# A change to a kernel

A Trainium2 kernel in raw Bass. Each change is traced through the code before it is run; then its result is given, and at the end why.

## The inputs

From the reference program:

~~~python
kernel_name = 'mk_decoder_preln_d1_seqx_r4_77c778'
~~~

The reference program's inputs, by name, type and shape:

~~~text
x: float32 [2, 1024, 256]
ctx_1024: float32 [2, 154, 256]
L0_attn_Wq: float32 [256, 256]
L0_attn_bq: float32 [256]
L0_attn_Wk: float32 [256, 256]
L0_attn_bk: float32 [256]
L0_attn_Wv: float32 [256, 256]
L0_attn_bv: float32 [256]
L0_xattn_g1: float32 [256]
L0_xattn_b1: float32 [256]
L0_xattn_g2: float32 [256]
L0_xattn_b2: float32 [256]
L0_xattn_Wq: float32 [256, 512]
L0_xattn_Wkv: float32 [256, 1024]
L0_xattn_Wout: float32 [512, 256]
L0_xattn_bout: float32 [256]
L0_ffn_Wr: float32 [256, 8]
L0_ffn_br: float32 [8]
L0_ffn_W1: float32 [8, 256, 256]
L0_ffn_b1: float32 [8, 256]
L0_ffn_W2: float32 [8, 256, 256]
L0_ffn_b2: float32 [8, 256]
~~~

## The kernel

This version passes the check below. Parts that the changes do not touch are left out, as marked.

~~~python
from contextlib import ExitStack
import concourse.bass as bass
from concourse import mybir
ALU = mybir.AluOpType
ACT = mybir.ActivationFunctionType
AX = mybir.AxisListType.X
F32 = mybir.dt.float32
F32R = mybir.dt.float32r
BF16 = mybir.dt.bfloat16
I32 = mybir.dt.int32
P = 128
B, S, D = 2, 1024, 256
M = 154
CT = 77
H, DH = 8, 64
E = 8
KB = D // P
TB = S // P
T = B * TB
N = B * S
CAP = N // E
REM = M - P
HG = 4
RK = HG * REM
NBLK = H + H // HG
HM = H * M
REC = D + 4
EPS = 1e-5
FAR = 4096.0
SIMG = [(0, 3), (3, 6), (6, 8)]
SLAB = 212800
OUT_SPLIT = 6
def at(off, n):
    return slice(off, off + n) if isinstance(off, int) else bass.ds(off, n)
def batch_of(t):
    return t // TB if isinstance(t, int) else (t >> 3).with_bounds(min_val=0, max_val=B - 1)
def known_zero(t):
    return isinstance(t, int) and t == 0
def build(nc, x, ctx_in, Wq, bq, Wk, bk, Wv, bv, g1, b1, g2, b2, WqX, Wkv, Wout, bout, Wr, br, W1, fb1, W2, fb2, out):
    X = x.rearrange("b (t p) d -> p (b t) d", p=P)
    OUT = out.rearrange("b s d -> (b s) d")
    slots = nc.dram_tensor("slots", [N, REC], F32)
    def row(v):
        return v.rearrange("(a n) -> a n", a=1)
    sizes = {F32: 4, F32R: 4, I32: 4, BF16: 2}
    with ExitStack() as whole:
        def sem(ctx, name):
            return ctx.enter_context(nc.semaphore(name))
        slab = whole.enter_context(nc.sbuf_tensor("slab", [P, SLAB], mybir.dt.uint8))
        origin = nc.sbuf_base - SLAB
        def lay(start, things):
            made = []
            for name, shape, dt in things:
                n = sizes[dt]
                for k in shape[1:]:
                    n *= k
                start = (start + 31) // 32 * 32
                made.append(nc.alloc_sbuf_tensor_at(name, shape, dt, offset=origin + start))
                start += n
            assert start <= SLAB, (start, SLAB)
            return made, start
        ps = whole.enter_context(nc.psum_tensor("ps", [P, 8, 512], F32))
# ... lines 63 to 68 left out
        KW_AT = end = (end + 31) // 32 * 32
        (KWh, KWl), end = lay(end, [(f"KW{s}", [P, B * KB * HM], F32R) for s in "hl"])
        VW_AT = end
        (VWh, VWl), end = lay(end, [(f"VW{s}", [P, B * NBLK * D], F32R) for s in "hl"])
        XR_AT = end
        (xr,), end = lay(end, [("xr", [P, T * D], F32)])
        XT_AT = end
        (xhTh, xhTl), end = lay(end, [(f"xhT{s}", [P, B * KB * S], F32R) for s in "hl"])
        V_AT = end
        (Vh, Vl), TEMP = lay(end, [(f"V{s}", [P, T * D], F32R) for s in "hl"])
        xr3 = xr[:].rearrange("p (t c) -> p t c", c=D)
        ROW = 4 * D
# ... lines 81 to 105 left out
        with ExitStack() as ph:
# ... lines 107 to 110 left out
            Q = {n: sem(ph, "a_" + n) for n in names}
# ... lines 112 to 127 left out
            VWG = [(0, 2), (1, 3), (4, 6), (5, 7)]
# ... lines 129 to 195 left out
                def rstd(c):
                    pool.wait_ge(Q["xvar"], 2 * c + 2)
                    g.tensor_tensor(xrs[:, 4 * c:4 * c + 4], xmv[:, 4 * c:4 * c + 4, 1], mhalf[:], ALU.pow).then_inc(Q["xrstd"], 1)
                    pool.wait_ge(Q["xrstd"], c + 1)
                def split_lo(n):
                    hi, raw, lo = splits[n][1:]
                    pool.wait_ge(Q["split_hi"], n + 1)
                    g.tensor_tensor(lo, raw, hi.bitcast(F32), ALU.subtract).then_inc(Q["split_done"], 1)
                def values_of_rest():
                    pool.wait_ge(Q["rem_zero"], 2)
                    pool.wait_ge(Q["unit_lo"], number[("kv", 7)] + 1)
                    made = 0
                    for src, dst in ((vTh, vremh), (vTl, vreml)):
                        for h in range(HG):
                            r, c = slice(64 * (h % 2), 64 * (h % 2) + 64), REM * h
                            g.tensor_copy(dst[r, :, h // 2:4:2, c:c + REM],
                                          src[r, h // 2:4:2, :].rearrange("p j (b m) -> p b j m", b=B)[:, :, :, P:M].bitcast(F32)).then_inc(Q["rem_done"], 1)
                            made += 1
                            pool.wait_ge(Q["rem_done"], made)
                def add_bv(c):
                    if c == 0:
                        pool.wait_ge(Q["bv_ld"], 16)
                    pool.wait_ge(Q["xh_done"], 4 * c + 4)
                    xc = xr3[:, 4 * c:4 * c + 4, :]
                    g.tensor_tensor(xc, xc, bvb[:].rearrange("p (a d) -> p a d", a=1).broadcast_to([P, 4, D]), ALU.add).then_inc(Q["bv_done"], 1)
# ... lines 221 to 248 left out
                def split_high(n):
                    ld, hi, raw = splits[n][:3]
                    act.wait_ge(Q[ld], 16)
                    a(hi, raw, ACT.Copy).then_inc(Q["split_hi"], 1)
# ... lines 253 to 283 left out
            def _(dve):
                v = nc.vector
                def x_stats(tiles):
                    for t in tiles:
# ... lines 288 to 291 left out
                        if t % 4 == 3:
# ... lines 293 to 295 left out
                            dve.wait_ge(Q["xstat"], 8 * c + 8)
                            v.tensor_scalar(xmv[:, 4 * c:t + 1, 1], xmv[:, 4 * c:t + 1, 1], EPS, None, ALU.add).then_inc(Q["xvar"], 1)
                            v.tensor_scalar(xnm[:, 4 * c:t + 1], xmv[:, 4 * c:t + 1, 0], -1.0, None, ALU.mult).then_inc(Q["xvar"], 1)
                def unit_low(q):
                    dve.wait_ge(Q["unit_hi"], number[q] + 1)
                    src, hi, lo = pieces(q)
                    v.tensor_tensor(lo, src, hi.bitcast(F32), ALU.subtract).then_inc(Q["unit_lo"], 1)
# ... lines 303 to 308 left out
                dve.wait_ge(Q["cstat"], 8)
                v.tensor_scalar(cmv[:, :, 1], cmv[:, :, 1], EPS, None, ALU.add).then_inc(Q["cvar"], 1)
                x_stats(range(4))
                unit_low(("at", 0))
                unit_low(("at", 1))
                dve.wait_ge(Q["crstd"], 1)
                for a in range(4):
                    v.tensor_scalar(ctx_n[:, a, :], ctx_n[:, a, :], cmv[:, a, 0:1], crs[:, a:a + 1],
                                    ALU.subtract, ALU.mult).then_inc(Q["cz"], 1)
                dve.wait_ge(Q["bias_ld"], 32)
                for n, (w, bias, to) in enumerate(((wqr[:, 0, :], bkb, wqbk[:, 0:1]), (wqr[:, 1, :], bkb, wqbk[:, 1:2]),
                                                   (wkr[:, 0, :], bqb, cb[:, 0:1]), (wkr[:, 1, :], bqb, cb[:, 1:2]),
                                                   (bqb[:], bkb, qk[:]))):
                    v.tensor_tensor_reduce(prod[:, n, :], w, bias[:], 1.0, 0.0, ALU.mult, ALU.add, to).then_inc(Q["dots_done"], 1)
                dve.wait_ge(Q["dots_done"], 5)
                for q in items:
# ... lines 325 to 343 left out
                    elif kind == "V":
                        dve.wait_ge(Q["v_hi"], t + 1)
                        c = slice(t * D, (t + 1) * D)
                        v.tensor_tensor(Vl[:, c], ps[:, 2 + t % 2, 0:D], Vh[:, c].bitcast(F32), ALU.subtract)
                        v.tensor_tensor(u[:, t:t + 1], ps[:, 2 + t % 2, D:D + 1], qk[:], ALU.add).then_inc(Q["v_lo"], 1)
                    else:
                        unit_low(q)
            @block.tensor
            def _(pe):
                def product(o, a, b, first=True, last=True):
                    nc.tensor.matmul(o, a[0], b[0], start=first, stop=False)
                    nc.tensor.matmul(o, a[0], b[1], start=False, stop=False)
                    return nc.tensor.matmul(o, a[1], b[0], start=False, stop=last)
# ... lines 357 to 416 left out
                for q in items:
                    t = q[1]
                    if q[0] == "T":
# ... lines 420 to 422 left out
                        for k in range(KB):
                            last = nc.tensor.transpose(ps[:, t % 2, k * P:(k + 1) * P], xh[:, t % 2, k * P:(k + 1) * P], ident[:])
                        last.then_inc(Q["xt_mm"], 1)
                    elif q[0] == "V":
                        pe.wait_ge(Q["xt_lo"], t + 1)
# ... lines 428 to 436 left out
                    else:
                        unit(q)
        def keep_warm(n):
            for _ in range(n):
                nc.tensor.matmul(ps[:, 0, 0:P], ones[:], ones[:], start=True, stop=True)
        PSC = D ** -0.5
        P2SC = DH ** -0.5
        with ExitStack() as ph:
# ... lines 445 to 486 left out
            Q = {n: sem(ph, n) for n in names}
            holes = [KW_AT, KW_AT + 4 * B * KB * HM, VW_AT, VW_AT + 4 * B * NBLK * D,
                     XT_AT, XT_AT + 4 * B * KB * S, V_AT, V_AT + 4 * T * D]
            W = {}
# ... lines 491 to 499 left out
            SPLIT = {T - 1: (4, 0), T: (3, 0), T + 1: (3, 2), T + 2: (2, 2)}
# ... lines 501 to 512 left out
            def rec_of(t):
                return rec_last if isinstance(t, int) and t == T - 1 else rec
            def idx_of(t):
                return idx_last if isinstance(t, int) and t == T - 1 else idx
            def p2_of(t):
                return (P2z, P2rz) if isinstance(t, int) and t == T - 1 else (P2, P2r)
            def p2t_of(t):
                return (P2Thz, P2Tlz) if isinstance(t, int) and t == T - 1 else (P2Th, P2Tl)
            def piece(i, part):
                e, n = order[i]
                return W[n, part, e // (E // 2)][:, e % (E // 2), :]
            block = ph.enter_context(nc.Block())
            BIG = ps[:].rearrange("p b n -> p (b n)")
            def bank(i):
                return ps[:, i, :]
            def out_bank(t):
                return bank(6 if isinstance(t, int) and t == T - 1 else 3)
            def z3_bank(t):
                return bank(5 if isinstance(t, int) and t == T - 1 else 4)
            def score_bank(t):
                return 6 if isinstance(t, int) and t == 1 else 1
            def r3_of(t):
                return r3s[t - (T - 4) if isinstance(t, int) and t > T - 4 else 0]
            LOOP = (5, T - 1)
            def slots_of(eng, slot, first):
                for s in range(first, LOOP[0]):
                    slot(s, s % 2)
                with eng.Fori(*LOOP, 2) as s:
                    slot(s, 1)
                    slot(s + 1, 0)
                slot(LOOP[1], 1)
            def pairs(t):
                return t // 2 + 1 if isinstance(t, int) else (t >> 1) + 1
            def live(t):
                return not isinstance(t, int) or 0 <= t < T
# ... lines 548 to 554 left out
                def rows_out(t):
                    sp.wait_ge(Q["rec_x"], t + 1)
                    sp.dma_start(OUT[at(t * P, P), :], rec_of(t)[:, 0:D]).then_inc(Q["x2_out"], 16)
# ... lines 558 to 570 left out
            def _(pe):
                def mm(o, a, b, first=False, last=False):
                    return nc.tensor.matmul(o, a, b, start=first, stop=last)
                def product(o, a, b, first=True, last=True):
                    mm(o, a[0], b[0], first)
                    mm(o, a[0], b[1])
                    return mm(o, a[1], b[0], False, last)
                def project(t):
                    if not isinstance(t, int) or t >= 2:
                        pe.wait_ge(Q["tp_lo"], 2 * (t - 1))
                    t_even = t if isinstance(t, int) else t.with_bounds(min_val=LOOP[0] + 1, max_val=T - 2)
                    for k in range(KB):
                        for d in range(KB):
                            o = at(batch_of(t) * ((KB - 1) * S) + d * S + t_even * P, 2 * P)
                            last = product(bank(4)[:, k * 2 * P:(k + 1) * 2 * P], (Ah[:, d, k * P:(k + 1) * P], Al[:, d, k * P:(k + 1) * P]),
                                           (xhTh[:, o], xhTl[:, o]), d == 0, d == KB - 1)
                    last.then_inc(Q["g_mm"], 1)
                def p_turn(t):
                    pe.wait_ge(Q["p_done"], t + 1)
                    if isinstance(t, int) and t + 1 >= T:
                        pe.wait_ge(Q["g_lo"], T // 2)
                    else:
                        pe.wait_ge(Q["g_lo"], pairs(t + 1))
                    if not isinstance(t, int) or t >= 3:
                        pe.wait_ge(Q["x2_done"], t - 2)
                    for n in range(TB):
                        last = nc.tensor.transpose(BIG[:, (3 * 4 + n) * P:(3 * 4 + n + 1) * P], Pr[:, n * P:(n + 1) * P], ident[:])
                        if n % 4 == 3:
                            last.then_inc(Q["tp_mm"], 1)
                def p2_turn(t):
                    pe.wait_ge(Q["x1_done"], T if isinstance(t, int) and t + 2 > T else t + 2)
                    pe.wait_ge(Q["p_done"], T if isinstance(t, int) and t + 3 > T else t + 3)
                    for n in range(NBLK):
                        if n % 4 == 0:
                            pe.wait_ge(Q["p2_done"], 3 * t + n // 4 + 1)
                        if n < H:
                            src, rows = p2_of(t)[0][:, n * M:n * M + P], P
                        else:
                            h = (n - H) * HG
                            src = p2_of(t)[1][:, h:h + HG, :].rearrange("p h m -> p (h m)")
                            rows = RK
                        last = nc.tensor.transpose(BIG[0:rows, n * P:(n + 1) * P], src, ident[:])
                        if n % 4 == 3 or n == NBLK - 1:
                            last.then_inc(Q["t2_mm"], 1)
                def sim(t):
                    pe.wait_ge(Q["xn_lo"], t + 1)
                    b = batch_of(t)
                    for g in range(3):
                        if g == 2 and (not isinstance(t, int) or t >= 3):
# ... lines 620 to 628 left out
                def z3_turn(t):
                    pe.wait_ge(Q["z3_done"], t + 1)
                    pe.wait_ge(Q["tp_lo"], 2 * T if isinstance(t, int) and t + 4 > T else 2 * (t + 4))
                    for k in range(KB):
                        d = slice(k * P, (k + 1) * P)
                        last = nc.tensor.transpose(z3_bank(t)[:, d], z3[:, d], ident[:])
                    last.then_inc(Q["zt3_mm"], 1)
                def pv(t):
                    b = batch_of(t)
                    for n in range(TB):
                        if n % 4 == 0:
                            pe.wait_ge(Q["tp_lo"], 2 * t + n // 4 + 1)
                        if n == 0 and (not isinstance(t, int) or t >= 2):
                            pe.wait_ge(Q["t2_lo"], 3 * (t - 1) - 2)
                        c = slice(n * P, (n + 1) * P)
                        o = at((b * TB + n) * D, D)
                        last = product(bank(0)[:, 0:D], (PTh[:, c], PTl[:, c]), (Vh[:, o], Vl[:, o]), n == 0, n == TB - 1)
                    last.then_inc(Q["pv_mm"], 1)
                def logits(t):
                    if known_zero(t):
                        pe.wait_ge(Q["par_ld"], 80)
                    pe.wait_ge(Q["zt3_sb"], t + 1)
                    for k in range(KB):
                        last = mm(z3_bank(t)[:, 0:E], z3T[:, k * P:(k + 1) * P], wr[:, k, :], k == 0, k == KB - 1)
                    last.then_inc(Q["lg_mm"], 1)
                def scores(t, odd):
                    pe.wait_ge(Q["g_lo"], pairs(t))
                    if not isinstance(t, int) or t >= 3:
                        pe.wait_ge(Q["t2_lo"], 3 * (t - 2) if not isinstance(t, int) or t - 2 <= T else 3 * T)
                    b = batch_of(t)
                    c = slice(odd * P, (odd + 1) * P)
                    for h in range(2):
                        for k in range(KB):
                            o = at((b * KB + k) * S + h * 512, 512)
                            last = product(bank(score_bank(t) + h), (GTh[:, k, c], GTl[:, k, c]), (xhTh[:, o], xhTl[:, o]), k == 0, k == KB - 1)
                    last.then_inc(Q["s_mm"], 1)
                def count(t, sim_tile):
                    pe.wait_ge(Q["oh_done"], t + 1)
                    pe.wait_ge(Q["exp2"], 3 * T if isinstance(sim_tile, int) and sim_tile >= T else 3 * sim_tile + 3)
                    mm(bank(7)[:, 0:E], tri[:], oh[:], True, False)
                    mm(bank(7)[:, 0:E], ones[:], racc[:], False, True).then_inc(Q["cnt_mm"], 1)
                def outp(t, blocks):
                    b = batch_of(t)
                    o_bank = out_bank(t)
                    p2h, p2l = p2t_of(t)
                    for n in blocks:
                        if n == 0:
                            pe.wait_ge(Q["tp_lo"], 2 * T if isinstance(t, int) and t + 3 > T else 2 * (t + 3))
                        if n % 4 == 0:
                            pe.wait_ge(Q["t2_lo"], 3 * t + n // 4 + 1)
                        rows = P if n < H else RK
                        c = slice(n * P, (n + 1) * P)
                        o = at((b * NBLK + n) * D, D)
                        last = product(o_bank[:, 0:D], (p2h[0:rows, c], p2l[0:rows, c]), (VWh[0:rows, o], VWl[0:rows, o]),
                                       n == 0, n == NBLK - 1)
                    if NBLK - 1 in blocks:
                        last.then_inc(Q["out_mm"], 1)
                def z_turn(t):
                    pe.wait_ge(Q["zn_done"], t + 1)
                    if not known_zero(t):
                        pe.wait_ge(Q["exp2"], 3 * (t - 1) + 1)
                    for k in range(KB):
                        d = slice(k * P, (k + 1) * P)
                        last = nc.tensor.transpose(bank(5)[:, d], zn[:, d], ident[:])
                    last.then_inc(Q["zt_mm"], 1)
# ... lines 694 to 728 left out
                pv(1)
                sim(0)
                scores(2, 0)
                z_turn(1)
                slots_of(pe, slot, 3)
                p2_turn(T - 3)
                p_turn(T - 1)
                sim(T - 2)
                z3_turn(T - 4)
                pv(T - 1)
                logits(T - 4)
                outp(T - 3, range(NBLK))
                z_turn(T - 1)
                count(T - 4, T - 2)
                sim(T - 1)
                p2_turn(T - 2)
                z3_turn(T - 3)
                logits(T - 3)
                count(T - 3, T - 1)
                outp(T - 2, range(4))
                p2_turn(T - 1)
                outp(T - 2, range(4, NBLK))
                outp(T - 1, range(NBLK))
                z3_turn(T - 2)
                logits(T - 2)
                z3_turn(T - 1)
                logits(T - 1)
                count(T - 2, T)
                count(T - 1, T)
                keep_warm(40)
            @block.scalar
            def _(act):
                a = nc.scalar.activation
                def p_hi(t):
                    for h in range(2):
                        act.wait_ge(Q["tp_mm"], 2 * t + h + 1)
                        a(PTh[:, h * 512:(h + 1) * 512], bank(3 + h), ACT.Copy).then_inc(Q["tp_hi"], 1)
                def p2_hi(t):
                    for g in range(3):
                        act.wait_ge(Q["t2_mm"], 3 * t + g + 1)
                        rows, n = (P, 512) if g < 2 else (RK, 256)
                        a(p2t_of(t)[0][0:rows, g * 512:g * 512 + n], bank(g)[0:rows, 0:n], ACT.Copy).then_inc(Q["t2_hi"], 1)
                def exp2(t):
                    for g in range(3):
                        act.wait_ge(Q["nb2_done"], 3 * t + g + 1)
                        for n in range(*SIMG[g]):
                            o = (n - SIMG[g][0]) * M
                            last = a(p2_of(t)[0][:, n * M:(n + 1) * M], bank(5 + g)[:, o:o + M], ACT.Exp, bias=nb2[:, n:n + 1], scale=P2SC,
                                     accum_out=ss2[:, n:n + 1])
                        last.then_inc(Q["exp2"], 1)
                def record(t):
                    if not known_zero(t) and rec_of(t) is rec:
                        act.wait_ge(Q["scattered"], 16 * t)
                        act.wait_ge(Q["x2_out"], 16 * t)
                    act.wait_ge(Q["mv3_done"], t + 1)
                    a(rec_of(t)[:, 0:D + 1], x2s[:, 0:D + 1], ACT.Copy).then_inc(Q["rec_x"], 1)
                def gate(t):
                    act.wait_ge(Q["nmx3_done"], t + 1)
                    if not known_zero(t):
                        act.wait_ge(Q["gate_done"], t)
                    a(e8, lg, ACT.Exp, bias=nmx3, scale=1.0, accum_out=se).then_inc(Q["e8_done"], 1)
                def exps(t):
                    act.wait_ge(Q["s_nb"], t + 1)
                    if not known_zero(t):
                        act.wait_ge(Q["tp_mm"], 2 * t)
                        act.wait_ge(Q["rs_done"], t)
                    o = score_bank(t) * 512
                    a(Pr[:], BIG[:, o:o + S], ACT.Exp, bias=nb, scale=PSC, accum_out=ssum).then_inc(Q["p_done"], 1)
                def xn_hi(t):
                    act.wait_ge(Q["zt_mm"], t + 1)
                    a(xnTh[:], bank(5)[:, 0:D], ACT.Copy).then_inc(Q["xn_hi"], 1)
                def g_hi(t):
                    act.wait_ge(Q["g_mm"], pairs(t))
                    for k in range(KB):
                        last = a(GTh[:, k, :], bank(4)[:, k * 2 * P:(k + 1) * 2 * P], ACT.Identity, bias=cb[:, k:k + 1], scale=1.0)
                    last.then_inc(Q["g_hi"], 1)
                def weights_hi(s):
                    for share in shares[s]:
                        for i in share:
                            e, n = order[i]
                            act.wait_ge(w_ld[n, e // (E // 2)], 16)
                            a(piece(i, 0), piece(i, 2), ACT.Copy).then_inc(w_hi, 1)
# ... lines 811 to 856 left out
            def _(pool):
# ... lines 858 to 860 left out
                pool.wait_ge(Q["const_c"], 2)
                g.tensor_scalar(desc[:], q8, -1.0, float(E), ALU.mult, ALU.add).then_inc(Q["const_c"], 1)
                g.tensor_scalar(base[:], q8, float(CAP), 0.0, ALU.mult, ALU.add).then_inc(Q["const_c"], 1)
                last_row = pool.to_reg(N - 1)
                pool.wait_ge(Q["par_ld"], 80)
                def affine(t):
                    pool.wait_ge(Q["v1_done"], t + 1)
                    g.tensor_tensor(r1, v1, mhalf[:, 0:1], ALU.pow).then_inc(Q["r1_done"], 1)
                    pool.wait_ge(Q["z_done"], t + 1)
                    g.tensor_tensor(zn[:], zn[:], g1b[:], ALU.mult).then_inc(Q["zg_done"], 1)
                    pool.wait_ge(Q["zg_done"], t + 1)
                    g.tensor_tensor(zn[:], zn[:], b1b[:], ALU.add).then_inc(Q["zn_done"], 1)
                def residual(t):
                    g.tensor_tensor(xr[:, at(t * D, D)], x1s[:], boutb[:], ALU.add).then_inc(Q["xb_done"], 1)
                def norm(t):
                    pool.wait_ge(Q["rs2_done"], t + 1)
                    p2, p2r = p2_of(t)
                    p3 = p2[:].rearrange("p (h m) -> p h m", h=H)
                    r3d = rs2.rearrange("p (h a) -> p h a", a=1)
                    for h in (slice(0, H // 2), slice(H // 2, H)):
                        g.tensor_tensor(p3[:, h, 0:P], p3[:, h, 0:P], r3d[:, h, :].broadcast_to([P, H // 2, P]), ALU.mult).then_inc(Q["p2_done"], 1)
                    g.tensor_tensor(p2r[:], p3[:, :, P:M], r3d.broadcast_to([P, H, REM]), ALU.mult).then_inc(Q["p2_done"], 1)
                def scatter(t):
                    pool.wait_ge(Q["idx_done"], t + 1)
                    pool.wait_ge(Q["token_set"], t + 1)
                    pool.nop(nofuse=True)
                    g.indirect_dma_start(out=slots[:, :], out_offset=bass.IndirectOffsetOnAxis(ap=idx_of(t)[:], axis=0),
                                         in_=rec_of(t)[:], in_offset=None, bounds_check=last_row,
                                         oob_is_err=False, engine_sem=Q["idx_read"]).then_inc(Q["scattered"], 16)
                def rstd3(t):
                    pool.wait_ge(Q["v3_done"], t + 1)
                    g.tensor_tensor(r3_of(t), v3, mhalf[:, 0:1], ALU.pow).then_inc(Q["r3_done"], 1)
                def weights_lo(s):
                    for i in shares[s][0]:
                        pool.wait_ge(w_hi, i + 1)
                        g.tensor_tensor(piece(i, 1), piece(i, 2), piece(i, 0).bitcast(F32), ALU.subtract).then_inc(w_pool, 1)
                def slot(s, odd):
                    if live(s - 1):
                        affine(s - 1)
                    if live(s - 2):
                        norm(s - 2)
                    if live(s - 1):
                        residual(s - 1)
                    if live(s - 4):
                        scatter(s - 4)
                    if live(s - 3):
                        rstd3(s - 3)
# ... lines 908 to 925 left out
            def _(dve):
                v = nc.vector
                def p_lo(t):
                    for h in range(2):
                        dve.wait_ge(Q["tp_hi"], 2 * t + h + 1)
                        c = slice(h * 512, (h + 1) * 512)
                        v.tensor_tensor(PTl[:, c], bank(3 + h), PTh[:, c].bitcast(F32), ALU.subtract).then_inc(Q["tp_lo"], 1)
                    v.reciprocal(rs, ssum).then_inc(Q["rs_done"], 1)
                def x2_p2lo(t, p):
                    def p2_lo(g):
                        if live(p):
                            dve.wait_ge(Q["t2_hi"], 3 * p + g + 1)
                            rows, n = (P, 512) if g < 2 else (RK, 256)
                            c = slice(g * 512, g * 512 + n)
                            p2h, p2l = p2t_of(p)
                            v.tensor_tensor(p2l[0:rows, c], bank(g)[0:rows, 0:n], p2h[0:rows, c].bitcast(F32), ALU.subtract).then_inc(Q["t2_lo"], 1)
                    if live(t):
                        dve.wait_ge(Q["out_mm"], t + 1)
                        dve.wait_ge(Q["xb_done"], t + 1)
                        if not known_zero(t):
                            dve.wait_ge(Q["rec_x"], t)
                            dve.wait_ge(Q["z3_done"], t)
                        v.tensor_tensor(x2s[:, 0:D], out_bank(t)[:, 0:D], xr[:, at(t * D, D)], ALU.add).then_inc(Q["x2_done"], 1)
                        dve.wait_ge(Q["x2_done"], t + 1)
                        dve.nop(nofuse=True)
                        v.bn_stats(st3, x2s[:, 0:D]).then_inc(Q["st3_done"], 1)
                    p2_lo(0)
                    if live(t):
                        dve.wait_ge(Q["st3_done"], t + 1)
                        dve.nop(nofuse=True)
                        v.bn_aggr(x2s[:, D:D + 2], st3).then_inc(Q["mv3_done"], 1)
                    p2_lo(1)
                    if live(t):
                        dve.wait_ge(Q["mv3_done"], t + 1)
                        v.tensor_scalar(v3, x2s[:, D + 1:D + 2], EPS, None, ALU.add).then_inc(Q["v3_done"], 1)
                    p2_lo(2)
                def max2(t):
                    for g in range(3):
                        dve.wait_ge(Q["sim_mm"], 3 * t + g + 1)
                        h0, h1 = SIMG[g]
                        v.tensor_reduce(mx2[:, h0:h1], bank(5 + g)[:, 0:(h1 - h0) * M].rearrange("p (h m) -> p h m", m=M), AX,
                                        ALU.max).then_inc(Q["max2"], 1)
                        dve.wait_ge(Q["max2"], 3 * t + g + 1)
                        v.tensor_scalar(nb2[:, h0:h1], mx2[:, h0:h1], -P2SC, None, ALU.mult).then_inc(Q["nb2_done"], 1)
                def z3t_copy(t):
                    dve.wait_ge(Q["zt3_mm"], t + 1)
                    v.tensor_copy(z3T[:], z3_bank(t)[:, 0:D]).then_inc(Q["zt3_sb"], 1)
                def x1_route1(t, r):
                    if live(t):
                        dve.wait_ge(Q["pv_mm"], t + 1)
                        dve.wait_ge(Q["rs_done"], t + 1)
                        if not known_zero(t):
                            dve.wait_ge(Q["xb_done"], t)
                        v.scalar_tensor_tensor(out=x1s[:], in0=bank(0)[:, 0:D], scalar=rs, in1=xr[:, at(t * D, D)], op0=ALU.mult,
                                               op1=ALU.add).then_inc(Q["x1_done"], 1)
                    if live(r):
                        if known_zero(r):
                            dve.wait_ge(Q["par_ld"], 80)
                        dve.wait_ge(Q["lg_mm"], r + 1)
                        v.tensor_tensor(lg, z3_bank(r)[:, 0:E], brb[:], ALU.add).then_inc(Q["lg_done"], 1)
                    if live(t):
                        dve.wait_ge(Q["x1_done"], t + 1)
                        dve.nop(nofuse=True)
                        v.bn_stats(st1, x1s[:]).then_inc(Q["st1_done"], 1)
                    if live(r):
                        dve.wait_ge(Q["lg_done"], r + 1)
                        v.tensor_reduce(mx3, lg, AX, ALU.max).then_inc(Q["mx3_done"], 1)
                    if live(t):
                        dve.wait_ge(Q["st1_done"], t + 1)
                        dve.nop(nofuse=True)
                        v.bn_aggr(mv1, st1).then_inc(Q["mv1_done"], 1)
                    if live(r):
                        dve.wait_ge(Q["mx3_done"], r + 1)
                        v.tensor_scalar(nmx3, mx3, -1.0, None, ALU.mult).then_inc(Q["nmx3_done"], 1)
                    if live(t):
                        dve.wait_ge(Q["mv1_done"], t + 1)
                        v.tensor_scalar(v1, mv1[:, 1:2], 1.0 + EPS, EPS * EPS, ALU.mult, ALU.add).then_inc(Q["v1_done"], 1)
                def zee(t):
                    dve.wait_ge(Q["r1_done"], t + 1)
                    if not known_zero(t):
                        dve.wait_ge(Q["zt_mm"], t)
                    v.tensor_scalar(zn[:], x1s[:], mv1[:, 0:1], r1, ALU.subtract, ALU.mult).then_inc(Q["z_done"], 1)
                def recip2(t):
                    dve.wait_ge(Q["exp2"], 3 * t + 3)
                    v.reciprocal(rs2, ss2).then_inc(Q["rs2_done"], 1)
                def route2(t):
                    dve.wait_ge(Q["e8_done"], t + 1)
                    v.scalar_tensor_tensor(out=w8, in0=e8, scalar=1.0, in1=desc[:], op0=ALU.is_ge, op1=ALU.mult).then_inc(Q["w8_done"], 1)
                    dve.wait_ge(Q["rec_x"], t + 1)
                    v.tensor_copy(rec_of(t)[:, REC - 1:REC].bitcast(I32), tokens[:, at(t, 1)]).then_inc(Q["token_set"], 1)
                    gt = rec_of(t)[:, D + 2:D + 3]
                    v.reciprocal(gt, se).then_inc(Q["gate_done"], 1)
                    dve.wait_ge(Q["w8_done"], t + 1)
                    v.tensor_reduce(wm, w8, AX, ALU.max).then_inc(Q["wm_done"], 1)
                    dve.wait_ge(Q["wm_done"], t + 1)
                    v.tensor_scalar(oh[:], w8, wm, None, ALU.is_equal).then_inc(Q["oh_done"], 1)
                    dve.wait_ge(Q["gate_done"], t + 1)
                    v.tensor_tensor(rec_of(t)[:, D + 1:D + 2], r3_of(t), gt, ALU.mult).then_inc(Q["rg_done"], 1)
                def smax(t):
                    dve.wait_ge(Q["s_mm"], t + 1)
                    o = score_bank(t) * 512
                    v.tensor_reduce(mx, BIG[:, o:o + S], AX, ALU.max).then_inc(Q["s_max"], 1)
                    dve.wait_ge(Q["s_max"], t + 1)
                    ut = u[:, at(t, 1)]
                    v.tensor_tensor(sh, mx, ut, ALU.add).then_inc(Q["s_sh"], 1)
                    dve.wait_ge(Q["s_sh"], t + 1)
                    v.tensor_scalar(nb, sh, ut, -PSC, ALU.subtract, ALU.mult).then_inc(Q["s_nb"], 1)
                def place(t):
                    dve.wait_ge(Q["cnt_mm"], t + 1)
                    cnt = bank(7)[:, 0:E]
                    v.tensor_scalar(far, cnt, float(CAP), FAR, ALU.is_ge, ALU.mult).then_inc(Q["far_done"], 1)
                    v.tensor_tensor(pb, cnt, base[:], ALU.add).then_inc(Q["pb_done"], 1)
                    v.tensor_tensor(racc[:], racc[:], oh[:], ALU.add).then_inc(Q["racc_done"], 1)
                    dve.wait_ge(Q["far_done"], t + 1)
                    dve.wait_ge(Q["pb_done"], t + 1)
                    v.tensor_tensor(far, far, pb, ALU.add).then_inc(Q["q1_done"], 1)
                    dve.wait_ge(Q["q1_done"], t + 1)
                    v.tensor_tensor(far, far, oh[:], ALU.mult).then_inc(Q["q2_done"], 1)
                    dve.wait_ge(Q["q2_done"], t + 1)
                    v.tensor_reduce(slot_at, far, AX, ALU.add).then_inc(Q["slot_done"], 1)
                    dve.wait_ge(Q["slot_done"], t + 1)
                    dve.wait_ge(Q["rg_done"], t + 1)
                    dve.wait_ge(Q["racc_done"], t + 1)
                    if not known_zero(t):
                        dve.wait_ge(Q["idx_read"], t)
                    v.tensor_copy(idx_of(t)[:], slot_at).then_inc(Q["idx_done"], 1)
                def xn_lo(t):
                    dve.wait_ge(Q["xn_hi"], t + 1)
                    v.tensor_tensor(xnTl[:], bank(5)[:, 0:D], xnTh[:].bitcast(F32), ALU.subtract).then_inc(Q["xn_lo"], 1)
                def g_lo(t):
                    dve.wait_ge(Q["g_hi"], pairs(t))
                    for k in range(KB):
                        last = v.scalar_tensor_tensor(out=GTl[:, k, :], in0=bank(4)[:, k * 2 * P:(k + 1) * 2 * P], scalar=cb[:, k:k + 1],
                                                      in1=GTh[:, k, :].bitcast(F32), op0=ALU.add, op1=ALU.subtract)
                    last.then_inc(Q["g_lo"], 1)
                def zee3(t):
                    dve.wait_ge(Q["r3_done"], t + 1)
                    v.tensor_scalar(z3[:], x2s[:, 0:D], x2s[:, D:D + 1], r3_of(t), ALU.subtract, ALU.mult).then_inc(Q["z3_done"], 1)
                def weights_lo(s):
                    for i in shares[s][1]:
                        dve.wait_ge(w_hi, i + 1)
                        v.tensor_tensor(piece(i, 1), piece(i, 2), piece(i, 0).bitcast(F32), ALU.subtract)
                def head(s):
                    x2_p2lo(s - 4, s - 3)
                    if live(s - 4):
                        zee3(s - 4)
                    p_lo(s - 1)
                    max2(s - 2)
                    if live(s - 4):
                        z3t_copy(s - 4)
                def rest(s, odd):
                    x1_route1(s - 1, s - 4)
                    recip2(s - 2)
                    zee(s - 1)
                    if live(s - 4):
                        route2(s - 4)
                    smax(s)
                    if live(s - 4):
                        place(s - 4)
                    xn_lo(s - 1)
                    if odd and live(s + 1):
                        g_lo(s + 1)
# ... lines 1088 to 1116 left out
                p_lo(T - 1)
                max2(T - 2)
                z3t_copy(T - 4)
                x1_route1(T - 1, T - 4)
                recip2(T - 2)
                zee(T - 1)
                route2(T - 4)
                x2_p2lo(T - 3, T)
                xn_lo(T - 1)
                zee3(T - 3)
                place(T - 4)
                weights_lo(T)
                max2(T - 1)
                z3t_copy(T - 3)
                recip2(T - 1)
                x1_route1(T, T - 3)
                x2_p2lo(T, T - 2)
                route2(T - 3)
                place(T - 3)
                weights_lo(T + 1)
                x2_p2lo(T, T - 1)
                weights_lo(T + 2)
                x2_p2lo(T - 2, T)
                zee3(T - 2)
                x2_p2lo(T - 1, T)
                z3t_copy(T - 2)
                zee3(T - 1)
                x1_route1(T, T - 2)
                z3t_copy(T - 1)
                route2(T - 2)
                x1_route1(T, T - 1)
                place(T - 2)
                route2(T - 1)
                place(T - 1)
        with ExitStack() as ph:
            things = [("nm", [P, E, 2], F32), ("b1c", [P, E * KB], F32)]
            for j in range(2):
                things += [(f"xg{j}", [P, 2, D], F32), (f"dTh{j}", [P, KB, CAP], F32R), (f"dTl{j}", [P, KB, CAP], F32R),
                           (f"hf{j}", [P, KB, CAP], F32), (f"hTh{j}", [P, KB, CAP], F32R), (f"hTl{j}", [P, KB, CAP], F32R),
                           (f"res{j}", [P, 2, D], F32)]
            (nm, b1c, *by_parity), _ = lay(TEMP, things)
            xg, dTh, dTl, hf, hTh, hTl, res = zip(by_parity[:7], by_parity[7:])
            rec = []
            for half in range(2):
                made, _ = lay(VW_AT + 4 * D * NBLK * (2 * half + 1), [(f"rec{e}", [P, 2, REC], F32) for e in range(4 * half, 4 * half + 4)])
                rec += made
            rec_ld = [sem(ph, f"rec_ld{e}") for e in range(E)]
            token_out = [sem(ph, f"token_out{j}") for j in range(2)]
            names = "b1_mm b1_done nm_done xg_done xt_mm dt_hi dt_lo h_mm hf_done ht_hi ht_lo o_mm t_done res_done".split()
            R = {n: sem(ph, "e_" + n) for n in names}
            block = ph.enter_context(nc.Block())
            def steps(slot):
                for s in range(E + 1):
                    slot(s)
            def here(e):
                return 0 <= e < E
            def w_of(n, e):
                return [W[n, part, e // (E // 2)][:, e % (E // 2), :] for part in range(2)]
            @block.sync
            def _(sp):
                for e in range(0, E, 2):
                    sp.dma_start(rec[e][:], slots[e * CAP:(e + 1) * CAP, :].rearrange("(i p) c -> p i c", p=P)).then_inc(rec_ld[e], 16)
            @block.tensor
            def _(pe):
                def product(o, a, b, first, last):
                    nc.tensor.matmul(o, a[0], b[0], start=first, stop=False)
                    nc.tensor.matmul(o, a[0], b[1], start=False, stop=False)
                    return nc.tensor.matmul(o, a[1], b[0], start=False, stop=last)
                pe.wait_ge(b1_ld, 16)
                nc.tensor.transpose(ps[:, 6, 0:E * KB], b1rows[:], ident[0:E * KB, 0:E * KB]).then_inc(R["b1_mm"], 1)
                def first(e):
                    j = e % 2
                    wh, wl = w_of(0, e)
                    pe.wait_ge(R["dt_lo"], e + 1)
                    if e >= 2:
                        pe.wait_ge(R["hf_done"], e - 1)
                    for f in range(KB):
                        for k in range(KB):
                            c = slice(k * D + f * P, k * D + (f + 1) * P)
                            last = product(ps[:, 2 + j, f * CAP:(f + 1) * CAP], (wh[:, c], wl[:, c]),
                                           (dTh[j][:, k, :], dTl[j][:, k, :]), k == 0, k == KB - 1)
                    last.then_inc(R["h_mm"], 1)
                def turn(e):
                    j = e % 2
                    pe.wait_ge(R["xg_done"], 2 * e + 2)
                    if e >= 2:
                        pe.wait_ge(R["dt_lo"], e - 1)
                    for k in range(KB):
                        for i in range(2):
                            o = k * CAP + i * P
                            last = nc.tensor.transpose(ps[:, j, o:o + P], xg[j][:, i, k * P:(k + 1) * P], ident[:])
                    last.then_inc(R["xt_mm"], 1)
                def second(e):
                    j = e % 2
                    wh, wl = w_of(1, e)
                    pe.wait_ge(R["ht_lo"], e + 1)
                    if e >= 2:
                        pe.wait_ge(R["t_done"], 2 * e - 2)
                    for i in range(2):
                        for f in range(KB):
                            c, w = slice(i * P, (i + 1) * P), slice(f * D, (f + 1) * D)
                            last = product(ps[:, 4 + 2 * i + j, 0:D], (hTh[j][:, f, c], hTl[j][:, f, c]), (wh[:, w], wl[:, w]),
                                           f == 0, f == KB - 1)
                        last.then_inc(R["o_mm"], 1)
                def slot(s):
                    if here(s):
                        first(s)
                    if here(s + 2):
                        turn(s + 2)
                    if here(s - 1):
                        second(s - 1)
                keep_warm(48)
                turn(0)
                turn(1)
                steps(slot)
            @block.scalar
            def _(act):
                a = nc.scalar.activation
                for e in range(1, E, 2):
                    act.dma_start(rec[e][:], slots[e * CAP:(e + 1) * CAP, :].rearrange("(i p) c -> p i c", p=P)).then_inc(rec_ld[e], 16)
                def gated(e):
                    act.wait_ge(R["nm_done"], e + 1)
                    if e >= 2:
                        act.wait_ge(R["xt_mm"], e - 1)
                    for i in range(2):
                        a(xg[e % 2][:, i, :], rec[e][:, i, 0:D], ACT.Identity, bias=nm[:, e, i:i + 1],
                          scale=rec[e][:, i, D + 1:D + 2]).then_inc(R["xg_done"], 1)
                def turned(e):
                    act.wait_ge(R["xt_mm"], e + 1)
                    a(dTh[e % 2][:], ps[:, e % 2, :].rearrange("p (k c) -> p k c", k=KB), ACT.Copy).then_inc(R["dt_hi"], 1)
                def slot(s):
                    j = s % 2
                    if here(s):
                        act.wait_ge(R["h_mm"], s + 1)
                        for f in range(KB):
                            last = a(hf[j][:, f, :], ps[:, 2 + j, f * CAP:(f + 1) * CAP], ACT.Relu,
                                     bias=b1c[:, s * KB + f:s * KB + f + 1], scale=1.0)
                        last.then_inc(R["hf_done"], 1)
                        act.wait_ge(R["hf_done"], s + 1)
                        a(hTh[j][:], hf[j][:], ACT.Copy).then_inc(R["ht_hi"], 1)
                    if here(s + 2):
                        turned(s + 2)
                    if here(s + 3):
                        gated(s + 3)
                gated(0)
                gated(1)
                act.wait_ge(R["b1_mm"], 1)
                a(b1c[:], ps[:, 6, 0:E * KB], ACT.Copy).then_inc(R["b1_done"], 1)
                turned(0)
                gated(2)
                turned(1)
                act.wait_ge(R["b1_done"], 1)
                steps(slot)
            @block.vector
            def _(dve):
                v = nc.vector
                def shift(e):
                    dve.wait_ge(rec_ld[e], 16)
                    v.scalar_tensor_tensor(out=nm[:, e, :], in0=rec[e][:, :, D], scalar=-1.0, in1=rec[e][:, :, D + 1],
                                           op0=ALU.mult, op1=ALU.mult).then_inc(R["nm_done"], 1)
                def turned(e):
                    j = e % 2
                    dve.wait_ge(R["dt_hi"], e + 1)
                    v.tensor_tensor(dTl[j][:], ps[:, j, :].rearrange("p (k c) -> p k c", k=KB), dTh[j][:].bitcast(F32),
                                    ALU.subtract).then_inc(R["dt_lo"], 1)
                def slot(s):
                    if here(s):
                        j = s % 2
                        dve.wait_ge(R["ht_hi"], s + 1)
                        v.tensor_tensor(hTl[j][:], hf[j][:], hTh[j][:].bitcast(F32), ALU.subtract).then_inc(R["ht_lo"], 1)
                    if here(s + 2):
                        turned(s + 2)
                    if here(s - 1):
                        e, j = s - 1, (s - 1) % 2
                        if e == 0:
                            dve.wait_ge(b2_ld, 16)
                        if e >= 2:
                            dve.wait_ge(token_out[j], 32 * (e // 2))
                        for i in range(2):
                            r = rec[e][:, i, :]
                            dve.wait_ge(R["o_mm"], 2 * e + i + 1)
                            v.tensor_tensor(res[j][:, i, :], ps[:, 4 + 2 * i + j, 0:D], b2r[:, e * D:(e + 1) * D], ALU.add).then_inc(R["t_done"], 1)
                            dve.wait_ge(R["t_done"], 2 * e + i + 1)
                            v.scalar_tensor_tensor(out=res[j][:, i, :], in0=res[j][:, i, :], scalar=r[:, D + 2:D + 3], in1=r[:, 0:D],
                                                   op0=ALU.mult, op1=ALU.add).then_inc(R["res_done"], 1)
                for e in range(E):
                    shift(e)
                    if e in (3, 5):
                        turned((e - 3) // 2)
                steps(slot)
            @block.gpsimd
            def _(pool):
                g = nc.gpsimd
                last_row = pool.to_reg(N - 1)
                for e in range(E):
                    for i in range(2):
                        pool.wait_ge(R["res_done"], 2 * e + i + 1)
                        tok = rec[e][:].bitcast(I32)[:, i, REC - 1:REC]
                        g.indirect_dma_start(out=OUT, out_offset=bass.IndirectOffsetOnAxis(ap=tok, axis=0),
                                             in_=res[e % 2][:, i, :], in_offset=None, bounds_check=last_row,
                                             oob_is_err=False).then_inc(token_out[e % 2], 16)
                for j in range(2):
                    pool.wait_ge(token_out[j], 16 * E)
_INS = ["x", "ctx_1024", "L0_attn_Wq", "L0_attn_bq", "L0_attn_Wk", "L0_attn_bk", "L0_attn_Wv", "L0_attn_bv", "L0_xattn_g1",
        "L0_xattn_b1", "L0_xattn_g2", "L0_xattn_b2", "L0_xattn_Wq", "L0_xattn_Wkv", "L0_xattn_Wout", "L0_xattn_bout",
        "L0_ffn_Wr", "L0_ffn_br", "L0_ffn_W1", "L0_ffn_b1", "L0_ffn_W2", "L0_ffn_b2"]
def kernel(**inputs):
# ... lines 1324 to 1328 left out
    for name in _INS:
        a = np.ascontiguousarray(inputs[name])
        arrays[f"in_{name}"] = a
        args.append(nc.dram_tensor(f"in_{name}", a.shape, mybir.dt.from_np(a.dtype), kind="ExternalInput").ap())
    args.append(nc.dram_tensor("out_rows", (B, S, D), F32, kind="ExternalOutput").ap())
# ... lines 1334 to 1337 left out
~~~

## The check

Each version is built for the chip and then run in the instruction-level simulator with its race detector on. The run must end, and the outputs must be finite and agree with the reference within bounds. A version can fail by a data race, a semaphore race, a deadlock, NaN or inf, wrong values, a read of memory that it has not written, or a refusal by the build. The simulator fills memory that was never written with NaN and refuses most reads of bytes that still belong to an earlier tile. The race detector takes semaphore waits and drains, with what follows from them, as order. Queue order serves between TensorE's matmuls and transposes, except in the row-tile case below; on another engine it does not order a compute instruction's write after an earlier compute instruction's read, whatever the distance. It also counts as data races, when nothing orders them, two engines on one PSUM bank and 32-partition quadrant, reads included; two matmuls from different row tiles of one tiling mode into one bank and quadrant; and two Pool instructions in which different Q7 cores both read or both write the same 16 partitions, the cores being counted from each operand's start partition. A wait on an engine's compute instruction covers its earlier compute instructions. Most reads of SBUF or PSUM bytes last written under another tensor's name are refused, padding included.

## Change 1, to the kernel above

~~~diff
--- before.py
+++ after.py
@@ -598,6 +598,8 @@
                         if n % 4 == 3:
                             last.then_inc(Q["tp_mm"], 1)
                 def p2_turn(t):
+                    if isinstance(t, int) and t == T - 1:
+                        pe.wait_ge(Q["t2_lo"], 3 * (T - 1))
                     pe.wait_ge(Q["x1_done"], T if isinstance(t, int) and t + 2 > T else t + 2)
                     pe.wait_ge(Q["p_done"], T if isinstance(t, int) and t + 3 > T else t + 3)
                     for n in range(NBLK):
@@ -744,9 +746,9 @@
                 p2_turn(T - 2)
                 z3_turn(T - 3)
                 logits(T - 3)
-                count(T - 3, T - 1)
                 outp(T - 2, range(4))
                 p2_turn(T - 1)
+                count(T - 3, T - 1)
                 outp(T - 2, range(4, NBLK))
                 outp(T - 1, range(NBLK))
                 z3_turn(T - 2)
@@ -1132,9 +1134,9 @@
                 x1_route1(T, T - 3)
                 x2_p2lo(T, T - 2)
                 route2(T - 3)
-                place(T - 3)
                 weights_lo(T + 1)
                 x2_p2lo(T, T - 1)
+                place(T - 3)
                 weights_lo(T + 2)
                 x2_p2lo(T - 2, T)
                 zee3(T - 2)
@@ -1162,7 +1164,7 @@
                 rec += made
             rec_ld = [sem(ph, f"rec_ld{e}") for e in range(E)]
             token_out = [sem(ph, f"token_out{j}") for j in range(2)]
-            names = "b1_mm b1_done nm_done xg_done xt_mm dt_hi dt_lo h_mm hf_done ht_hi ht_lo o_mm t_done res_done".split()
+            names = "b1_mm b1_done nm_done xg0_done xg_done xt_mm dt_hi dt_lo h_mm hf_done ht_hi ht_lo o_mm t_done res_done".split()
             R = {n: sem(ph, "e_" + n) for n in names}
             block = ph.enter_context(nc.Block())
             def steps(slot):
@@ -1198,7 +1200,10 @@
                     last.then_inc(R["h_mm"], 1)
                 def turn(e):
                     j = e % 2
-                    pe.wait_ge(R["xg_done"], 2 * e + 2)
+                    if e == 0:
+                        pe.wait_ge(R["xg0_done"], 2)
+                    else:
+                        pe.wait_ge(R["xg_done"], 2 * e)
                     if e >= 2:
                         pe.wait_ge(R["dt_lo"], e - 1)
                     for k in range(KB):
@@ -1225,7 +1230,7 @@
                         turn(s + 2)
                     if here(s - 1):
                         second(s - 1)
-                keep_warm(48)
+                keep_warm(72)
                 turn(0)
                 turn(1)
                 steps(slot)
@@ -1258,7 +1263,6 @@
                         turned(s + 2)
                     if here(s + 3):
                         gated(s + 3)
-                gated(0)
                 gated(1)
                 act.wait_ge(R["b1_mm"], 1)
                 a(b1c[:], ps[:, 6, 0:E * KB], ACT.Copy).then_inc(R["b1_done"], 1)
@@ -1301,6 +1305,11 @@
                                                    op0=ALU.mult, op1=ALU.add).then_inc(R["res_done"], 1)
                 for e in range(E):
                     shift(e)
+                    if e == 0:
+                        dve.wait_ge(R["nm_done"], 1)
+                        for i in range(2):
+                            v.tensor_scalar(xg[0][:, i, :], rec[0][:, i, 0:D], rec[0][:, i, D + 1:D + 2], nm[:, 0, i:i + 1],
+                                            ALU.mult, ALU.add).then_inc(R["xg0_done"], 1)
                     if e in (3, 5):
                         turned((e - 3) // 2)
                 steps(slot)
~~~

### Trace

1. The diff, hunk by hunk. T = 16.
- `p2_turn(T - 1)` gains `pe.wait_ge(Q["t2_lo"], 45)`; it writes PSUM banks 0, 1, 2.
- PE tail: `count(T - 3, T - 1)` (bank 7, `oh`, `racc`, `cnt_mm`) moves from before `outp(T - 2, range(4))` to after `p2_turn(T - 1)`.
- DVE tail: `place(T - 3)` moves behind `weights_lo(T + 1)` and `x2_p2lo(T, T - 1)`.
- Expert phase: a new semaphore `xg0_done`; `turn` waits on it for e = 0, and on `xg_done >= 2 * e` otherwise.
- `keep_warm(72)` replaces 48, in bank 0.
- ACT loses `gated(0)`; DVE writes `xg[0]` after `shift(0)`.

2. What did the moved `count` protect? Its `oh_done >= 14` is met by `route2(13)`, which on DVE follows `x2_p2lo(16, 14)`, the readers of banks 0 to 2 for tile 14. `p2_turn(15)` rewrites those banks and its other waits are `x1_done` 16, `p_done` 16 and `p2_done` 46 to 48. Without a replacement bank 1 and 2 reads could race. `p2_lo` increments `t2_lo` three times a tile, so tile 14 brings it to 45, the new wait. Those subtracts come after `t2_hi`, so the ACT copies of the same banks are covered too. `x1_done` 16 covers the DVE read of `bank(0)` from `pv(15)`, and `p_done` 16 covers the score reads of banks 1 and 2.

3. `outp(14, range(4))` now also runs before the `oh_done` wait, and writes bank 3. Could `x2_p2lo(13, T)` still be reading bank 3? `outp` waits `t2_lo >= 3 * 14 + 1` = 43, met by `p2_lo(0)` of `x2_p2lo(T, T - 2)`. DVE issues that after `x2_p2lo(T - 3, T)`, and the check says that a wait on an engine's compute instruction covers its earlier compute instructions. `tp_lo >= 32` covers the last softmax halves in banks 3 and 4. This closes.

4. The open accumulation in bank 3 between `range(4)` and `range(4, NBLK)` now has `count` inside as well as the transposes. Can either clear its bits? The Trainium skill's PSUM page confines a `first_mm` clear to the output's own bank. The transposes are in banks 0 to 2 and `count` in bank 7, so bank 3 keeps its sum.

5. Bank 7 for `count(13, 15)`: earlier readers are `place(12)`, `max2(15)` and `exp2(15)`. The first two precede `route2(13)` on DVE, hence `oh_done` 14; `exp2 >= 48` closes the third. `outp(15)` goes to bank 6, which exp2(15) also reads; it still follows that wait on PE.

6. Does the new order deadlock? DVE after `route2(13)`: `x2_p2lo(16, 15)` waits `t2_hi` 46, from `p2_hi(15)` on ACT, from `t2_mm` 46, from `p2_turn(15)`. That needs `t2_lo` 45 (already done by DVE), `p2_done` 46 from `norm(15)`, and nothing from `place(13)` in the printed code. Then `place(13)` waits `cnt_mm` 14, which PE issues right after `p2_turn(15)`. PE next runs `outp(14, 4..9)` with `t2_lo` 44 and 45, and `outp(15)` with 46 to 48, already issued by DVE. Then `z3_turn(14)` waits `z3_done` 15, whose DVE chain waits `out_mm` 15. No cycle here.

7. The Pool and ACT tails are left out. Pool's `scatter(13)` waits `idx_done` 14, now later; a cycle would need it ahead of `norm(15)` on Pool. The printed part of Pool's `slot` has `norm(s - 2)` before `scatter(s - 4)`, but the tail's own order is not visible. On ACT, `record(14)` waits `scattered` 224, which needs `scatter(13)`. Could it sit before `p2_hi(15)`? `record(14)` also waits `mv3_done` 15, made by `x2_p2lo(14, T)`, which already stood after `x2_p2lo(T, T - 1)`; so in the version that passes it must follow `p2_hi(15)`. ACT closes; Pool stays a small uncertainty.

8. Data of `place(13)`: `oh` and `racc` are read by `count(13)`, and `place` writes `racc` only after `cnt_mm` 14. `route2(14)` overwrites `oh` still later. `count(14)` waits `oh_done` 15, which is after `place(13)` on DVE, covering both `racc` and bank 7. `idx` is guarded by `scattered` 208, which `record(13)` waits for ahead of `rec_x` 14, on which `route2(13)` waits. `x2_p2lo(T, T - 1)` writes only the low half, `P2Tlz`. Moving past it changes no value.

9. New `xg[0]` producer. `shift(0)` waits `rec_ld[0]`, writes `nm[:, 0, :]` and increments `nm_done`; `dve.wait_ge(R["nm_done"], 1)` follows. This wait matters: the VectorE page warns that a per-partition scalar read just after its writer is stale without one. Both operations come behind it in the queue. The arithmetic is `rec * rec[D+1] + nm`, equal to the ACT Identity with that scale and bias apart from rounding. Both pointer scalars are F32, and all operands lie in SBUF from partition 0, so the instruction is legal.

10. Counts: `gated(1)` brings `xg_done` to 2, `gated(2)` to 4, `gated(7)` to 14. `turn(e)` needs 2e: 2, 4, ..., 14. `xg0_done` reaches 2 from DVE alone, exactly the value `turn(0)` needs. Each semaphore has one incrementing engine, so no other increment can stand in.

11. Overwrite of `xg[0]` by `gated(2)` on ACT: it waits `xt_mm >= 1`, made by `turn(0)`, which waited `xg0_done >= 2`. That orders both the write after DVE's write and the write after PE's read. `xg[0]` is fully written for i = 0 and 1 under its own name before `turn(0)`.

12. Startup progress: DVE does shifts 0 to 3, then `turned(0)` waits `dt_hi` 1. ACT does `gated(1)` (`nm_done` 2), copies `b1c` after `b1_mm`, then `turned(0)` on `xt_mm` 1. PE does the b1 transpose, warm matmuls, `turn(0)` and `turn(1)`. `gated(2)` needs `nm_done` 3, before DVE blocks. `turned(1)` needs `xt_mm` 2. All advance. Removing `gated(0)` takes no wait another line needs: `gated(1)` waits `nm_done` 2.

13. `keep_warm(72)` writes bank 0 before `turn(0)` on the same engine; ACT and DVE read bank 0 only after `xt_mm` and `dt_hi`. The b1 read of bank 6 stays ordered before `second(0)` through `ht_lo`. One more semaphore is a small growth in a phase that lists 15 plus ten.

14. Weighing: no fault followed from the printed lines. The riskiest new access is `p2_turn(15)` on banks 0 to 2, closed by `pe.wait_ge(Q["t2_lo"], 3 * (T - 1))`; the DVE write of `xg[0]` is closed by `xg0_done` and `xt_mm`. What remains is the unseen Pool tail, where a deadlock would arise only if `scatter(13)` preceded `norm(15)`. The forecast is a pass.

Verdict before the run: it passes the check (chance of passing: 88 in 100).

### Result

The version passed the check.

## Why change 1 passed

A near version failed with a data race:

~~~text
PsumBankConflict: PSUM bank conflict (core 0): PE WRITE(ps) and the earlier Activation READ(ps) both use PSUM bank 1, partitions 0-31, and nothing orders them: the earlier instruction is Activation instruction #367 and engine PE is only synchronized with Activation instructions through #366.
Prior Instruction I-3425 : ACT Activation wait:S[t2_mm]>=44 out=[dt.float32r@P2Th_1177_set+512:[[1280, 128], [1, 512]]] in=[dt.float32@ps_set+512:[[4096, 128], [1, 512]], 0, 1, 0] func=ActivationFunctionType.Copy  update:S[t2_hi]++1
[cut]
~~~

From that version to this one:

~~~diff
--- before.py
+++ after.py
@@ -599,4 +599,6 @@
                             last.then_inc(Q["tp_mm"], 1)
                 def p2_turn(t):
+                    if isinstance(t, int) and t == T - 1:
+                        pe.wait_ge(Q["t2_lo"], 3 * (T - 1))
                     pe.wait_ge(Q["x1_done"], T if isinstance(t, int) and t + 2 > T else t + 2)
                     pe.wait_ge(Q["p_done"], T if isinstance(t, int) and t + 3 > T else t + 3)
@@ -1163,5 +1165,5 @@
             rec_ld = [sem(ph, f"rec_ld{e}") for e in range(E)]
             token_out = [sem(ph, f"token_out{j}") for j in range(2)]
-            names = "b1_mm b1_done nm_done xg_done xt_mm dt_hi dt_lo h_mm hf_done ht_hi ht_lo o_mm t_done res_done".split()
+            names = "b1_mm b1_done nm_done xg0_done xg_done xt_mm dt_hi dt_lo h_mm hf_done ht_hi ht_lo o_mm t_done res_done".split()
             R = {n: sem(ph, "e_" + n) for n in names}
             block = ph.enter_context(nc.Block())
@@ -1199,5 +1201,8 @@
                 def turn(e):
                     j = e % 2
-                    pe.wait_ge(R["xg_done"], 2 * e + 2)
+                    if e == 0:
+                        pe.wait_ge(R["xg0_done"], 2)
+                    else:
+                        pe.wait_ge(R["xg_done"], 2 * e)
                     if e >= 2:
                         pe.wait_ge(R["dt_lo"], e - 1)
@@ -1259,5 +1264,4 @@
                     if here(s + 3):
                         gated(s + 3)
-                gated(0)
                 gated(1)
                 act.wait_ge(R["b1_mm"], 1)
@@ -1302,4 +1306,9 @@
                 for e in range(E):
                     shift(e)
+                    if e == 0:
+                        dve.wait_ge(R["nm_done"], 1)
+                        for i in range(2):
+                            v.tensor_scalar(xg[0][:, i, :], rec[0][:, i, 0:D], rec[0][:, i, D + 1:D + 2], nm[:, 0, i:i + 1],
+                                            ALU.mult, ALU.add).then_inc(R["xg0_done"], 1)
                     if e in (3, 5):
                         turned((e - 3) // 2)
~~~

The change moves `count(T - 3, T - 1)` behind `p2_turn(T - 1)`. `count` begins with `pe.wait_ge(Q["oh_done"], t + 1)`, here 14. DVE reaches that increment in `route2(T - 3)`, issued after `x2_p2lo(T, T - 2)`, whose subtracts wait on `t2_hi`. So the old order put the ACT copies and DVE subtracts of tile 14 in banks 0 to 2 before the transposes of tile 15 there.

With `count` moved, `outp(T - 2, range(4))` reaches only `t2_lo` 43, which covers bank 0's group. The added `pe.wait_ge(Q["t2_lo"], 3 * (T - 1))`, 45, restores the rest: each `p2_lo(g)` waits for `t2_hi` of its group before reading the bank, then increments `t2_lo`.

The near version lacks those two lines. Its message shows ACT reading bank 1 after `t2_mm` >= 44, which is 3 * 14 + 1 + 1: `p2_hi(14)`, group 1. A PE write of the same bank, likely a transpose of `p2_turn(15)`, is synchronized only through ACT instruction #366, one short of #367. The rule, from the check and the PSUM page, is that two engines on one bank and quadrant need an order.

The `xg0_done` lines that also differ concern another phase and another buffer.

On a chip. No chip run of this version is shown, and a pass in the simulator leaves that open.

The trace in hindsight. The forecast was right. Step 2 decided it: it named `oh_done` 14 as the lost protection of banks 0 to 2 and `t2_lo` 45 as its replacement, covering the ACT copies through `t2_hi`. The near version's message confirms that hazard on bank 1.

Step 13's count, "15 plus ten", holds: `names` now has 15 entries (14 before), beside eight `rec_ld` and two `token_out`.

Step 7 left the Pool tail open because its lines are left out; the pass settles that no deadlock arises there. The ACT part of step 7 inferred hidden order from the passing version, which the result supports.

To carry over. When a PE instruction group is moved later, list what its semaphore wait transitively ordered for the groups it used to precede, and check that every PSUM bank they rewrite still has a wait covering its last ACT and DVE readers, not just the first bank.
